# A change to a kernel

A Trainium2 kernel in raw Bass. Each change is traced through the code before it is run; then its result is given, and at the end why.

## The inputs

From the reference program:

~~~python
kernel_name = 'mk_macaron_d2_jaxref_r8_c91a48'
~~~

The reference program's inputs, by name, type and shape:

~~~text
L0_attn_x: float32 [2, 1024, 256]
L0_attn_w_qkv: float32 [6144, 256]
L0_attn_w_out: float32 [256, 2048]
L0_ffn_w_gate_up: float32 [2048, 256]
L0_ffn_w_proj: float32 [256, 1024]
L1_attn_W_Q: float32 [256, 256]
L1_attn_W_K: float32 [256, 256]
L1_attn_W_V: float32 [256, 256]
L1_ffn_gate_w: float32 [8, 256]
L1_ffn_gate_b: float32 [8]
L1_ffn_W1: float32 [8, 128, 256]
L1_ffn_W2: float32 [8, 256, 128]
L1_ffn_W3: float32 [8, 128, 256]
L1_ffn_Ws1: float32 [128, 256]
L1_ffn_Ws2: float32 [256, 128]
L1_ffn_Ws3: float32 [128, 256]
~~~

## The kernel

This version passes the check below. Parts that the changes do not touch are left out, as marked.

~~~python
import math
from collections import namedtuple
import numpy as np
import concourse.bass as bass
from concourse import mybir
from concourse.alu_op_type import AluOpType as ALU
B, S, D = 2, 1024, 256
P = 128
TT = S // P
DC = D // P
HALF = 512
NHALF = S // HALF
TPH = HALF // P
# ... lines 14 to 18 left out
NE, EI = 8, 128
NX = NE + 1
QUARTERS = B * NHALF
GAMMA, SCALE_BASE = 0.96875, 64
# ... lines 23 to 25 left out
def shape_tables():
# ... lines 27 to 33 left out
    half = D // 2
    vec = ((np.arange(0, D, 2, dtype=f) + f(0.4 * D)) / f(1.4 * D)).astype(f)
    scale = (vec[None, :] ** (t / f(SCALE_BASE))[:, None]).astype(f)
# ... lines 37 to 39 left out
    down = (f(1.0) / scale).astype(f)
    xpos = np.stack([x.T for x in (cos * scale, sin * scale, cos * down, sin * down)], 1).astype(f).copy()
# ... lines 42 to 49 left out
class Signal:
    def __init__(self, sem, stages, per_pair, per_head, first):
        self.sem, self.stages, self.per_pair, self.per_head, self.first = sem, stages, per_pair, per_head, first
    def at(self, b, n):
        done = 0
        for count, chunk in self.stages:
            if 0 < n <= count:
                return done + ((n - 1) // chunk * B + b) * chunk + (n - 1) % chunk + 1
            done, n = done + B * count, n - count
        raise ValueError(n)
    def before(self, b, stage):
        return sum(B * count for count, _ in self.stages[:stage]) + b * self.stages[stage][0]
# ... lines 62 to 65 left out
def build_program(nc, x, w_qkv, w_out, w_gu, w_proj, W_Q, W_K, W_V, gate_w, gate_b, W1, W2, W3, Ws1, Ws2, Ws3,
# ... lines 67 to 70 left out
    AX = mybir.AxisListType.X
# ... lines 72 to 74 left out
    def sb(name, shape, dt):
        n = size_of[dt]
        for s in shape[1:]:
            n *= s
        t = nc.alloc_sbuf_tensor_at(name, list(shape), dt, offset=place["at"])
        place["at"] += -(-n // 32) * 32
        return t
# ... lines 82 to 85 left out
    X = sb("X", [P, B, TT, D], f32)
# ... lines 87 to 92 left out
    gwT_lo = sb("gwT_lo", [P, DC, NE], fp16)
    gb = sb("gb", [P, NE], f32)
    stats = sb("stats", [P, B, TT, 6], f32)
    mean = sb("mean", [P, B, TT], f32)
    dev = sb("dev", [P, B, TT], f32)
    ve = sb("ve", [P, B, TT], f32)
    rstd = sb("rstd", [P, B, TT], f32)
    w_sq = sb("w_sq", [P, 4 + SQ_PIECES], f32)
    identb = sb("identb", [P, P], bf16)
    ones_all = sb("ones_all", [P, P], f32)
    w_norm = sb("w_norm", [P, 4], f32)
    w_root = sb("w_root", [P, 4], f32)
    w_pow = sb("w_pow", [P, 4], f32)
    w_inv = sb("w_inv", [P, 4], f32)
    w_back = sb("w_back", [P, 4], f32)
    s_scale = sb("s_scale", [P, 1], f32)
    l_sq = sb("l_sq", [P, 2, NX], f32)
# ... lines 110 to 123 left out
    XN = sb("XN", [P, TT, D], f32)
# ... lines 125 to 128 left out
    N_NORM_LOADS = NX + DC
    N_SQUARES = 2 * NX + DC
# ... lines 131 to 149 left out
    def q_tiles(name, dt, of_gu, of_p):
        tiles = []
        for part, groups, at in (("gu", NG_GU, of_gu), ("p", NG_P, of_p)):
            place["at"] = at
            tiles.append(sb(f"{name}_{part}", [P, groups, GROUP] if dt is not f32 or "raw" in name else [P, groups], dt))
        return tiles
# ... lines 156 to 244 left out
    MOE_X = [FFN_X[1] + TT, FFN_X[1] + TT + NX * TT + TT]
    RET_X = MOE_X[0] + NX * TT
    X_STAGES = [(TT, TT), (HEADS * TT, 2 * TT), (TT, TT), (NX * TT, NX * TT), (TT, TT), (NX * TT, NX * TT)]
    LN_X = [FFN_X[0], ATT_X, FFN_X[1], MOE_X[0], RET_X, MOE_X[1]]
    NLN = len(LN_X)
    def x_final(b, l, t):
        if l in (4, NLN):
            return x_added.before(0, l - 1) + TPH * down_no[NX - 1, NHALF * b + t // TPH] + t % TPH + 1
        return x_added.at(b, LN_X[l] - TT + t + 1)
# ... lines 254 to 264 left out
    SLOTS = 2 * TT
# ... lines 266 to 332 left out
    LN_SIDE = {"first": (1, 1), "last": (0, 2), "tail": (0, 2)}
# ... lines 334 to 347 left out
    with ctx:
        def signal(name, per_b=0, per_pair=0, stages=1, per_head=0, first=0):
            parts = [(per_b // stages, per_b // stages)] * stages if isinstance(per_b, int) else per_b
            return Signal(ctx.enter_context(nc.semaphore(name)), parts, per_pair, per_head, first)
        two_banks = [ctx.enter_context(nc.psum_tensor(f"banks{i}", [P, 2 * HALF], f32)) for i in range(4)]
        bank = [two_banks[i // 2][:, (i % 2) * HALF:(i % 2 + 1) * HALF] for i in range(8)]
# ... lines 354 to 361 left out
        setup_T, setup_copied, setup_copied_v = signal("setup_T"), signal("setup_copied"), signal("setup_copied_v")
        x_in = [signal(f"x_in{b}") for b in range(B)]
        x_out = signal("x_out")
        x_added = signal("x_added", X_STAGES, SLOTS, first=B * TT)
        N_LN_STEPS = 6
        ln_stats, ln_step = signal("ln_stats", NLN * TT, stages=NLN), signal("ln_step", NLN * NHALF * N_LN_STEPS, stages=NLN)
        ln_var, ln_rstd = signal("ln_var", NLN * NHALF, stages=NLN), signal("ln_rstd", NLN * NHALF, stages=NLN)
        xn_ready = signal("xn_ready", NLN * TT, stages=NLN)
        xT_psum, xT_hi_done, xT_done = (signal(n, NLN * NHALF * DC, stages=NLN) for n in ("xT_psum", "xT_hi_done", "xT_done"))
        gate_ready, up_ready, silu_done, h_ready, h_hi_done, h_sq_done = (
            signal(n, per_head=NS) for n in ("gate_ready", "up_ready", "silu_done", "h_ready", "h_hi_done", "h_sq_done"))
        h_lo_pool, h_lo_done = signal("h_lo_pool"), signal("h_lo_done")
        lo_before_pool, lo_before_vector = (0, N_POOL_LO), (0, NS - N_POOL_LO)
        sq_added = signal("sq_added", per_head=len(PHASES) * (FT - 1))
# ... lines 376 to 381 left out
        mo_gate, mo_up, mo_silu, mo_h_ready, mo_hi_done, mo_lo_done = (
            signal(n, per_head=QUARTERS * NX) for n in ("mo_gate", "mo_up", "mo_silu", "mo_h_ready", "mo_hi_done", "mo_lo_done"))
        mo_down = signal("mo_down", per_head=2 * QUARTERS * NX)
# ... lines 385 to 424 left out
        UPS = ([(0, 0), (1, 0), (0, 1), (1, 1), (2, 0), (2, 1), (0, 2), (1, 2), (2, 2), (0, 3), (1, 3), (2, 3)]
# ... lines 426 to 428 left out
        NU = len(UPS)
# ... lines 430 to 432 left out
        downs_after, at_down = [], 0
        for i in range(NU):
            count = 0 if i < FIRST_DOWN else 2 if i in TWO_DOWNS else 1
            downs_after.append(range(at_down, at_down + count))
# ... lines 437 to 443 stand in the diff
        LN_AFTER = next(i for i in range(NU) if LAST_OF_FIRST in downs_after[i])
        assert LN_AFTER + 4 < NU
        assert sorted(DOWNS) == sorted(UPS)
        RET_QK = [(m, half) for half in range(NHALF) for m in range(2)]
        N_RET_SPLIT = 5
        MIX_BANK = [(4, 5, 6, 7, 4, 5, 6, 7), (4, 5, 6, 7, 4, 5, 2, 3)]
        SCORES_FIRST, SCORES_LN = 6, 8
# ... lines 451 to 455 left out
        def _(sp):
# ... lines 457 to 465 left out
            sp.dma_start(X[:, 0], x[0].rearrange("(t p) d -> p t d", p=P)).then_inc(x_in[0].sem, 16)
# ... lines 467 to 482 left out
            def load_for_norm(k):
                if k >= 2:
                    sp.wait_ge(l_squared.sem, 2 * (k - 1))
                if k < NX:
                    load_into(k, k)
                    return
                for m, w in enumerate((W_Q, W_K, W_V)):
                    sp.dma_start(moe_raw[:, k % 2, m, :], w[(k - NX) * P:(k - NX + 1) * P]).then_inc(moe_in[k % 2].sem, 16)
            def load_expert(q):
                if q >= 2:
                    sp.wait_ge(mo_wT.sem, 2 * (q - 1))
                else:
                    sp.wait_ge(l_squared.sem, 2 * NX + q + 1)
                load_into(N_NORM_LOADS + q, q % NX)
# ... lines 497 to 501 left out
            sp.dma_start(X[:, 1], x[1].rearrange("(t p) d -> p t d", p=P)).then_inc(x_in[1].sem, 16)
# ... lines 503 to 512 left out
            for p in range(NP):
                n = p // B
                for z in range(SLOTS):
                    block, cols = z // 4, slice(z % 4 * P, (z % 4 + 1) * P)
# ... lines 517 to 538 left out
            sp.wait_ge(x_added.sem, x_added.before(0, 3))
            for m, w in enumerate((W_Q, W_K, W_V)):
                sp.dma_start(r_raw[:, m], w.rearrange("(c p) o -> p c o", p=P)).then_inc(ret_in.sem, 16)
            for q in range(4, 2 * NX):
# ... lines 543 to 547 left out
            for b in range(B):
                dst = out.rearrange("b (h t p) d -> b h p t d", p=P, h=NHALF)[b:b + 1]
                for half in range(NHALF):
                    sp.wait_ge(x_added.sem, x_final(b, NLN, (half + 1) * TPH - 1))
                    sp.dma_start(dst[:, half].rearrange("a p t d -> p (a t) d"),
                                 X[:, b, half * TPH:(half + 1) * TPH, :]).then_inc(x_out.sem, 16)
            sp.wait_ge(x_out.sem, B * NHALF * 16)
        @block.gpsimd
        def _(pool):
            def rsqrt_ln(b, l, half):
                pool.wait_ge(ln_var.sem, ln_var.at(b, NHALF * l + half + 1))
                tiles = slice(half * TPH, (half + 1) * TPH)
                nc.gpsimd.tensor_tensor(rstd[:, b, tiles], ve[:, b, tiles], neg_half[:, tiles], ALU.pow).then_inc(ln_rstd.sem, 1)
            rsqrt_ln(0, 0, 0)
            def ffn(f, l):
                def lo(s):
                    pool.wait_ge(h_hi_done.sem, h_hi_done.in_head(f, s + 1))
                    at = (slice(None), s // FT % NHALF, s % FT, slice(None))
# ... lines 566 to 576 left out
                def rsqrt_rms(phase):
                    pool.wait_ge(ms_ready.sem, ms_ready.in_head(f, phase + 1))
                    tiles = slice(phase % NHALF * TPH, (phase % NHALF + 1) * TPH)
                    nc.gpsimd.tensor_tensor(inv05[:, tiles], ms4[:, tiles], neg_half[:, tiles], ALU.pow).then_inc(inv_ready.sem, 1)
                rsqrt_ln(0, l, 1)
                for s in range(NS):
                    phase, ht = s // FT, s % FT
                    if phase and ht == SQUARES_AFTER:
                        if phase < 3:
                            rsqrt_ln(1, l, phase - 1)
                        else:
                            rsqrt_ln(0, l + 1, 1)
# ... lines 589 to 596 left out
                    if phase == 2 and ht == 4:
                        rsqrt_ln(0, l + 1, 0)
# ... lines 599 to 607 left out
            def rope_lo(j, c):
                r, k = j // 4, QKO[j % 4]
                cols = slice(k % 2 * HALF, (k % 2 + 1) * HALF)
# ... lines 611 to 613 left out
            def attention_pair(body, base):
# ... lines 615 to 628 left out
                for s in range(SLOTS if has_slots(body) else 1):
# ... lines 630 to 643 left out
                    if body == "last" and s == 8:
                        rsqrt_ln(0, 2, 0)
            def attention():
# ... lines 647 to 653 left out
                for half in range(NHALF):
                    rsqrt_ln(1, 1, half)
# ... lines 656 to 661 left out
            def experts(m, l):
                rsqrt_ln(1, l, 0)
                rsqrt_ln(1, l, 1)
                for i, (e, c) in enumerate(UPS):
                    slot = (m * NX + e) % LAG
# ... lines 667 to 669 left out
                    if m == 0 and i == LN_AFTER:
                        rsqrt_ln(0, l + 1, 0)
                        rsqrt_ln(0, l + 1, 1)
            def rotation(b, groups):
                for g in groups:
                    m, half = RET_QK[g]
                    cols = slice(half * HALF, (half + 1) * HALF)
                    pool.wait_ge(r_cosine_even.sem, r_cosine_even.at(b, g + 1))
                    nc.gpsimd.tensor_tensor(rot[:, g % 2, 0, :], rot[:, g % 2, 0, :], rot[:, g % 2, 1, :], ALU.subtract).then_inc(r_even.sem, 1)
                    for n, (which, chunk) in enumerate(((2, 1), (0, 0))):
                        pool.wait_ge(r_qhi.sem, r_qhi.at(b, 2 * g + n + 1))
                        nc.gpsimd.tensor_tensor(rq_lo[:, m, chunk, cols], rot[:, g % 2, which, :], fl(rq_hi[:, m, chunk, cols]),
                                                ALU.subtract).then_inc(r_qlo.sem, 1)
            def retention(b, l):
                of_x, l_next = ((1, l), (0, l + 1))[b]
                if b:
                    for half in range(NHALF):
                        rsqrt_ln(of_x, l_next, half)
                rotation(b, (2, 3))
                for i, (nh, mt, c0) in enumerate(RET_STEPS):
                    pool.wait_ge(r_athi.sem, r_athi.at(b, i + 1))
                    nc.gpsimd.tensor_tensor(at_lo[:, mt, c0:], ra_[:, i % 4, c0:], fl(at_hi[:, mt, c0:]),
                                            ALU.subtract).then_inc(r_atlo.sem, 1)
                if b < B - 1:
                    rotation(b + 1, (0, 1))
            ffn(0, 0)
            attention()
            ffn(1, 2)
            experts(0, 3)
            for half in range(NHALF):
                rsqrt_ln(1, 4, half)
            rotation(0, (0, 1))
            for b in range(B):
                retention(b, 4)
            experts(1, 5)
        @block.scalar
        def _(act):
            copy = ACT.Copy
            def doubled_abs(i):
                act.wait_ge(w_in[i].sem, 16)
                nc.scalar.activation(of_part(q_abs2, i), of_part(raw, i), ACT.Abs, scale=2.0).then_inc(w_abs[i].sem, 1)
            def bf16_of(i):
                nc.scalar.activation(of_part(q_w, i), of_part(raw, i), copy).then_inc(w_bf16[i].sem, 1)
            def scaled(i):
                act.wait_ge(quant_step[i].sem, 2)
                to, scale = of_part(q_scaled, i), of_part(q_scale, i)
                nc.scalar.activation(to, scale.unsqueeze(2).broadcast_to([P, scale.shape[1], GROUP]), copy).then_inc(w_scaled[i].sem, 1)
# ... lines 717 to 732 left out
            def weights_squared(piece):
                m, heads = piece // 4, slice(piece % 4 * HEADS // 4, (piece % 4 + 1) * HEADS // 4)
# ... lines 735 to 800 left out
            def weights_hi(m, src, ready):
                act.wait_ge(w_psum.sem, ready)
                act.wait_ge(w_scales.sem, N_SCALES)
                nc.scalar.activation(aT_hi[:, m].rearrange("p c o -> p (c o)"), src, copy,
                                     scale=w_inv[:, m:m + 1]).then_inc(w_hi_done.sem, 1)
# ... lines 806 to 817 left out
            def attention_pair(body, base):
# ... lines 819 to 822 left out
                def exponentials(z):
# ... lines 824 to 829 left out
                    nc.scalar.activation(Pm[:, k, :], two_banks[z % 2][:], ACT.Exp, bias=nbias[:, z:z + 1],
                                         scale=s_scale[:], accum_out=rsum[:, z:z + 1]).then_inc(exp_done.sem, 1)
# ... lines 832 to 845 left out
                def norm_squares(k):
                    act.wait_ge(moe_in[k % 2].sem, 48 * (k // 2 + 1))
                    raw = moe_raw[:, k % 2]
                    if k < NX:
                        nc.scalar.activation(raw[:, 0:2, :], raw[:, 0:2, :], ACT.Square, accum_out=l_sq[:, 0, k:k + 1]).then_inc(l_squared.sem, 1)
                        nc.scalar.activation(raw[:, 2, :], raw[:, 2, :], ACT.Square, accum_out=l_sq[:, 1, k:k + 1]).then_inc(l_squared.sem, 1)
                    else:
                        nc.scalar.activation(raw, raw, ACT.Square, accum_out=l_sq_r[:, k - NX:k - NX + 1]).then_inc(l_squared.sem, 1)
                def side_work(side):
# ... lines 855 to 862 left out
                    elif side.name == "ln":
                        of_x, l = LN_SIDE[body]
                        ln_hi_part(of_x, l, side.i // DC, side.i % DC, src)
                    elif side.name == "wo":
                        act.wait_ge(wo_psum.sem, of_head(wo_psum, 1))
                        nc.scalar.activation(oT_hi[:].rearrange("p r d -> p (r d)"), src, copy,
                                             scale=w_back[:, 2:3]).then_inc(wo_hi_done.sem, 1)
# ... lines 870 to 913 left out
            def expert_weights_hi(q):
# ... lines 915 to 917 left out
                nc.scalar.activation(w13_hi[q % LAG][:].rearrange("p a c i -> p (a c i)"), bank[6], copy,
                                     scale=l_inv[:, 0:1]).then_inc(mo_whi.sem, 1)
                act.wait_ge(mo_wT.sem, 2 * q + 2)
                nc.scalar.activation(w2_hi[q % LAG][:], bank[7][:, 0:D], copy, scale=l_inv[:, 1:2]).then_inc(mo_whi.sem, 1)
            def experts(m, l):
                q0 = m * NX
                def silu_hi(i):
# ... lines 925 to 928 left out
                    nc.scalar.activation(mo_s[:, i % 2, :], bank[2 * (i % 2)], ACT.Silu, scale=l_back[:, 0:1]).then_inc(mo_silu.sem, 1)
                    act.wait_ge(mo_h_ready.sem, mo_h_ready.in_head(m, i + 1))
                    nc.scalar.activation(mT_hi[:, (q0 + e) % LAG, c, :], mo_h[:, i % 2, :], copy).then_inc(mo_hi_done.sem, 1)
                def logits_copy(b):
                    if b:
                        act.wait_ge(mo_logits.sem, mo_logits.at(b - 1, m + 1))
                    for half in range(NHALF):
                        act.wait_ge(lgT_psum.sem, lgT_psum.at(b, m * NHALF + half + 1))
                        nc.scalar.activation(lgT[:, half * HALF:(half + 1) * HALF], bank[4 + 2 * b + half][0:NE, :], copy,
                                             scale=w_back[0:NE, 3:4]).then_inc(lgT_copied.sem, 1)
# ... lines 939 to 941 left out
                for i in range(NU):
# ... lines 943 to 951 left out
                    if m == 0 and i == NU - 2:
# ... lines 953 to 959 left out
            def retention_weights_hi(part):
                act.wait_ge(ret_in.sem, 16 * 3)
                if part == 2:
                    nc.scalar.activation(r_hi[:, part], r_raw[:, part], copy, scale=l_inv[:, 2:3]).then_inc(r_hi_done.sem, 1)
                    return
                raw = r_raw[:, part].rearrange("p c (i two) -> p c i two", two=2)
                for odd in range(2):
                    nc.scalar.activation(r_hi[:, part, :, odd * P:(odd + 1) * P], raw[:, :, :, odd], copy,
                                         scale=l_inv[:, 2:3]).then_inc(r_hi_done.sem, 1)
            def rotation(b, groups):
                for g in groups:
                    m, half = RET_QK[g]
                    for n, (which, chunk, sig) in enumerate(((2, 1, r_odd), (0, 0, r_even))):
                        act.wait_ge(sig.sem, sig.at(b, g + 1))
                        nc.scalar.activation(rq_hi[:, m, chunk, half * HALF:(half + 1) * HALF], rot[:, g % 2, which, :],
                                             copy).then_inc(r_qhi.sem, 1)
            def retention(b, l):
                def v_hi(t):
                    act.wait_ge(r_v_ready.sem, r_v_ready.at(b, t + 1))
                    nc.scalar.activation(rv_hi[:, t, :], bank[4 + t % 4][:, 0:D], copy).then_inc(r_vhi.sem, 1)
                of_x, l_next = ((1, l), (0, l + 1))[b]
                for t in range(TPH):
# ... lines 982 to 991 stand in the diff
                    act.wait_ge(r_decayed.sem, r_decayed.at(b, i + 1))
                    if i == TPH:
                        act.wait_ge(r_out.sem, r_out.at(b, TPH))
                    nc.scalar.activation(at_hi[:, mt, c0:], ra_[:, i % 4, c0:], copy).then_inc(r_athi.sem, 1)
                ln_hi(of_x, l_next, 1)
                if b < B - 1:
                    rotation(b + 1, (0, 1))
                else:
                    expert_weights_hi(NX)
                    expert_weights_hi(NX + 1)
# ... lines 1002 to 1005 left out
            rotation(0, (0,))
# ... lines 1007 to 1010 left out
        def _(dve):
            nc.disable_value_cache = True
            def ln_statistics(b, l, t):
                if l:
                    dve.wait_ge(x_added.sem, x_final(b, l, t))
                nc.vector.bn_stats(stats[:, b, t, :], X[:, b, t, :]).then_inc(ln_stats.sem, 1)
            def ln_variance(b, l, half):
                step = [(NHALF * l + half) * N_LN_STEPS]
                tiles = slice(half * TPH, (half + 1) * TPH)
                def done(ins):
                    step[0] += 1
                    ins.then_inc(ln_step.sem, 1)
                def joined():
                    dve.wait_ge(ln_step.sem, ln_step.at(b, step[0]))
                mean_e, m2_e, mean_o, m2_o = (stats[:, b, tiles, i] for i in (1, 2, 4, 5))
                mean_, dev_, ve_ = (x[:, b, tiles] for x in (mean, dev, ve))
                dve.wait_ge(ln_stats.sem, ln_stats.at(b, l * TT + (half + 1) * TPH))
                done(nc.vector.tensor_tensor(mean_, mean_e, mean_o, ALU.add))
                done(nc.vector.tensor_tensor(dev_, mean_e, mean_o, ALU.subtract))
                done(nc.vector.tensor_tensor(ve_, m2_e, m2_o, ALU.add))
                joined()
                done(nc.vector.tensor_scalar(mean_, mean_, 0.5, None, ALU.mult))
                done(nc.vector.scalar_tensor_tensor(dev_, dev_, 0.25, dev_, ALU.mult, ALU.mult))
                done(nc.vector.tensor_scalar(ve_, ve_, 1.0 / D, LN_EPS, ALU.mult, ALU.add))
                joined()
                nc.vector.tensor_tensor(ve_, ve_, dev_, ALU.add).then_inc(ln_var.sem, 1)
            def ln_normalise(b, l, half, tiles=range(TPH)):
                dve.wait_ge(ln_rstd.sem, ln_rstd.at(b, NHALF * l + half + 1))
                for t in (half * TPH + j for j in tiles):
                    nc.vector.tensor_scalar(XN[:, t, :], X[:, b, t, :], mean[:, b, t:t + 1], rstd[:, b, t:t + 1],
                                            ALU.subtract, ALU.mult).then_inc(xn_ready.sem, 1)
# ... lines 1042 to 1044 left out
            def ln_lo(b, l, half):
                for c in range(DC):
                    ln_lo_part(b, l, half, c, bank[6 + c])
# ... lines 1048 to 1077 left out
            for t in range(TPH):
                ln_statistics(0, 0, t)
            ln_variance(0, 0, 0)
            mask(1)
            ln_normalise(0, 0, 0)
# ... lines 1083 to 1085 left out
            ln_lo(0, 0, 0)
            for n, i in enumerate(GU_BY_V):
                for t in (TPH + 2 * n, TPH + 2 * n + 1):
                    ln_statistics(0, 0, t)
# ... lines 1090 to 1092 left out
            ln_variance(0, 0, 1)
# ... lines 1094 to 1152 left out
            def ffn(f, l):
# ... lines 1154 to 1163 left out
                def lo(s):
                    dve.wait_ge(h_hi_done.sem, h_hi_done.in_head(f, s + 1))
                    at = (slice(None), s // FT % NHALF, s % FT, slice(None))
                    nc.vector.tensor_tensor(hT_lo[at], ff_h[:, s % 3, :], fl(hT_hi[at]), ALU.subtract).then_inc(h_lo_done.sem, 1)
                def mean_squares(phase):
                    dve.wait_ge(sq_psum.sem, sq_psum.in_head(f, phase + 1))
                    tiles = slice(phase % NHALF * TPH, (phase % NHALF + 1) * TPH)
                    nc.vector.tensor_scalar(ms4[:, tiles], bank[5][:, D:D + TPH], 4.0 / FF, 4 * RMS_EPS, ALU.mult, ALU.add).then_inc(ms_ready.sem, 1)
                def add(phase, j):
# ... lines 1173 to 1177 left out
                    nc.vector.scalar_tensor_tensor(X[:, b, t, :], src[:, 0:D], inv05[:, t:t + 1], X[:, b, t, :],
                                                   ALU.mult, ALU.add).then_inc(x_added.sem, 1)
                    ln_statistics(b, l + 1, t)
                for s in range(NS):
# ... lines 1182 to 1188 left out
                    if (f, s) == (0, 0):
                        ln_normalise(0, l, 1)
                    if (f, s) == (0, 4):
                        ln_lo(0, l, 1)
# ... lines 1193 to 1196 left out
                    if phase:
                        if ht == SQUARES_AFTER:
                            mean_squares(phase - 1)
                            if phase < 3:
                                ln_normalise(1, l, phase - 1)
                            else:
                                ln_normalise(0, l + 1, 1)
# ... lines 1204 to 1209 left out
                    if f and s == 0:
                        ln_variance(0, l, 1)
                    if f and s == 1:
                        ln_normalise(0, l, 1)
                    if f and s == 5:
                        ln_lo(0, l, 1)
                    if phase in (1, 2) and ht == 6:
                        ln_lo(1, l, phase - 1)
# ... lines 1218 to 1221 left out
                    if phase == 3:
                        if ht == 1:
                            ln_variance(0, l + 1, 1)
                        if ht == 3:
                            ln_lo(0, l + 1, 0)
                        if ht == 7:
                            ln_lo(0, l + 1, 1)
                    if f == 0 and phase == 1:
                        if ht == 0:
                            dve.wait_ge(x_in[1].sem, 16)
                        if ht < 2:
                            ln_statistics(1, 0, 2 * ht)
                            ln_statistics(1, 0, 2 * ht + 1)
                        if ht >= TPH:
                            ln_statistics(1, 0, ht)
                    if phase in (1, 2) and ht == 1:
                        ln_variance(1, l, phase - 1)
# ... lines 1239 to 1279 left out
            def attention_pair(body, base):
# ... lines 1281 to 1296 left out
                def second_part(side):
# ... lines 1298 to 1306 left out
                    elif side.name == "ln":
                        of_x, l = LN_SIDE[body]
                        ln_lo_part(of_x, l, side.i // DC, side.i % DC, src)
# ... lines 1310 to 1314 left out
                def add_head(side):
                    dve.wait_ge(op_psum.sem, of(op_psum, side.i + 1, side.d))
                    dve.wait_ge(rinv_done.sem, of(rinv_done, side.i // 2 + 1, side.d))
                    for j in range(2):
                        q = 2 * side.i + j
                        t = q % TT
                        of_x = (base + side.d) % B
                        nc.vector.scalar_tensor_tensor(X[:, of_x, t, :], bank[side.bank][:, j * D:(j + 1) * D], rinv[:, q:q + 1],
                                                       X[:, of_x, t, :], ALU.mult, ALU.add).then_inc(x_added.sem, 1)
                        if body in ("last", "tail") and side.d < 0 and q >= TT:
                            ln_statistics(of_x, 2, t)
                for s in range(SLOTS if has_slots(body) else TAIL):
                    if has_slots(body):
                        maximum(s)
                    if body == "first" and s == 0:
                        ln_normalise(1, 1, 0)
# ... lines 1331 to 1344 left out
                    if body == "first" and s in (4, 5):
                        ln_normalise(1, 1, 1, range(2 * (s - 4), 2 * (s - 4) + 2))
                    if body == "last" and s == 7:
                        ln_variance(0, 2, 0)
                    if body == "last" and s == 9:
                        ln_normalise(0, 2, 0)
            def attention():
                def pre(sig, i):
                    return sig.in_pair(0, i)
                def rope_lo(j):
                    k = PRE_QKO[j]
                    part = (slice(None), 0, k // 2, slice(k % 2 * HALF, (k % 2 + 1) * HALF))
# ... lines 1357 to 1367 left out
                ln_variance(1, 1, 0)
                dve.wait_ge(qk_lo.sem, pre(qk_lo, 1))
                rope_add(2, bank[4], pre)
                ln_variance(1, 1, 1)
# ... lines 1372 to 1382 left out
            def router_best(b, m):
# ... lines 1384 to 1392 left out
                bias = gb[:].unsqueeze(1).broadcast_to([P, TT, NE])
# ... lines 1394 to 1402 left out
                done(nc.vector.tensor_tensor(biased, score, bias, ALU.add))
# ... lines 1404 to 1408 left out
            def router_second(b, m):
# ... lines 1410 to 1418 left out
                bias = gb[:].unsqueeze(1).broadcast_to([P, TT, NE])
# ... lines 1420 to 1429 left out
            def experts(m, l):
# ... lines 1431 to 1437 left out
                def add(n):
                    e, c = DOWNS[n]
                    b, half = c // NHALF, c % NHALF
                    for i in range(2):
                        dve.wait_ge(mo_down.sem, mo_down.in_head(m, 2 * n + i + 1))
                        src = bank[down_bank[n] + i]
                        for j in range(2):
                            t = half * TPH + 2 * i + j
                            weight = dw05[:, b, t, e:e + 1] if e < NE else mo_back05[:]
                            nc.vector.scalar_tensor_tensor(X[:, b, t, :], src[:, j * D:(j + 1) * D], weight, X[:, b, t, :],
                                                           ALU.mult, ALU.add).then_inc(x_added.sem, 1)
                            if m == 0 and e == NX - 1:
                                ln_statistics(b, l + 1, t)
                q0 = m * NX
                for half in range(NHALF):
                    ln_variance(1, l, half)
                for i in range(NU):
                    product(i)
                    if i in (0, 1):
                        ln_normalise(1, l, i)
                    if i == 2:
                        router_best(0, m)
                    if i == 3:
                        ln_lo(1, l, 0)
                    if i == 4:
# ... lines 1463 to 1468 stand in the diff
                        router_best(1, m)
                    if i == 11:
                        router_second(1, m)
# ... lines 1472 to 1482 stand in the diff
                        retention_weights_lo((14, 19, 22).index(i))
                for n in TRAILING:
                    add(n)
                    if m == 0 and n == TRAILING[0]:
                        ln_lo(0, l + 1, 1)
            def retention_weights_lo(part):
# ... lines 1489 to 1495 left out
                for odd in range(2):
                    cols = slice(odd * P, (odd + 1) * P)
# ... lines 1498 to 1500 left out
            def rotation(b, groups):
                for g in groups:
                    m, half = RET_QK[g]
                    cols = slice(half * HALF, (half + 1) * HALF)
                    cosine, sine = xpos[:, 2 * m, cols], xpos[:, 2 * m + 1, cols]
                    even, odd, to = bank[2 * (g % 2)], bank[2 * (g % 2) + 1], rot[:, g % 2]
                    if (b, g) == (0, 0):
                        dve.wait_ge(tables_in.sem, 16 * 5)
                    dve.wait_ge(r_odd_ready.sem, r_odd_ready.at(b, g + 1))
                    if g >= 2:
                        dve.wait_ge(r_qlo.sem, r_qlo.at(b, 2 * (g - 1)))
                    elif b:
                        dve.wait_ge(r_qlo.sem, r_qlo.at(b - 1, 8))
                    nc.vector.tensor_tensor(to[:, 1, :], odd, sine, ALU.mult).then_inc(r_sine_odd.sem, 1)
                    dve.wait_ge(r_sine_odd.sem, r_sine_odd.at(b, g + 1))
                    nc.vector.tensor_tensor(odd, odd, cosine, ALU.mult).then_inc(r_cosine_odd.sem, 1)
                    dve.wait_ge(r_even_ready.sem, r_even_ready.at(b, g + 1))
                    nc.vector.tensor_tensor(to[:, 2, :], even, sine, ALU.mult).then_inc(r_sine_even.sem, 1)
                    nc.vector.tensor_tensor(to[:, 0, :], even, cosine, ALU.mult).then_inc(r_cosine_even.sem, 1)
                    dve.wait_ge(r_sine_even.sem, r_sine_even.at(b, g + 1))
                    dve.wait_ge(r_cosine_odd.sem, r_cosine_odd.at(b, g + 1))
                    nc.vector.tensor_tensor(to[:, 2, :], odd, to[:, 2, :], ALU.add).then_inc(r_odd.sem, 1)
            def retention(b, l):
# ... lines 1524 to 1533 left out
                    j0 = nh * HALF + c0 - mt * P
                    nc.vector.scalar_tensor_tensor(ra_[:, i % 4, c0:], bank[i % 4][:, c0:], rs_back[:], decay[:, j0:j0 + HALF - c0],
                                                   ALU.mult, ALU.mult).then_inc(r_decayed.sem, 1)
                def add(t):
                    dve.wait_ge(r_out.sem, r_out.at(b, t + 1))
                    nc.vector.scalar_tensor_tensor(X[:, b, t, :], bank[MIX_BANK[b][t]][:, 0:D], l_back[:, 2:3], X[:, b, t, :],
                                                   ALU.mult, ALU.add).then_inc(x_added.sem, 1)
                    ln_statistics(b, l + 1, t)
                of_x, l_next = ((1, l), (0, l + 1))[b]
                if b:
                    for half in range(NHALF):
                        ln_variance(of_x, l_next, half)
                for t in range(TPH):
                    v_lo(t)
                rotation(b, (2,))
                for t in range(TPH, TT):
                    v_lo(t)
                rotation(b, (3,))
                for i in range(RS):
                    decayed(i)
                    if i in (1, 3):
                        ln_normalise(of_x, l_next, i // 2)
                    if i == SCORES_FIRST - 1:
                        for t in range(TPH):
                            add(t)
                    if i == SCORES_LN:
                        ln_lo(of_x, l_next, 0)
                ln_lo(of_x, l_next, 1)
                if b < B - 1:
                    rotation(b + 1, (0, 1))
                for t in range(TPH, TT):
                    add(t)
                    if t >= TPH + 2 and b == B - 1:
                        expert_weights_lo(NX + t - TPH - 2)
            ffn(0, 0)
            attention()
            ffn(1, 2)
            experts(0, 3)
            for half in range(NHALF):
                ln_variance(1, 4, half)
            rotation(0, (0, 1))
            for b in range(B):
                retention(b, 4)
            experts(1, 5)
        @block.tensor
        def _(pe):
            nc.disable_value_cache = False
            def split3(to, hi, lo, rhs_hi, rhs_lo, first, last):
# ... lines 1582 to 1584 left out
            def transpose_part(b, l, half, c, to):
                for j in range(TPH):
                    t = half * TPH + j
                    if c == 0:
                        pe.wait_ge(xn_ready.sem, xn_ready.at(b, l * TT + t + 1))
                    last = nc.tensor.transpose(to[:, j * P:(j + 1) * P], XN[:, t, c * P:(c + 1) * P], ident[:])
                last.then_inc(xT_psum.sem, 1)
            def transpose_x(b, l, half):
                for c in range(DC):
                    transpose_part(b, l, half, c, bank[6 + c])
# ... lines 1595 to 1622 left out
            def x_ready(b, l, half):
                pe.wait_ge(xT_done.sem, xT_done.at(b, l * LN_GROUPS + DC * (half + 1)))
            def ffn(f, l):
# ... lines 1626 to 1630 left out
                def up(s):
                    phase, ht = s // FT, s % FT
                    b, half = PHASES[phase]
                    if ht == 0:
                        x_ready(b, l, half)
# ... lines 1636 to 1647 left out
                def squares(phase):
                    pe.wait_ge(sq_added.sem, sq_added.in_head(f, (phase + 1) * (FT - 1)))
                    if phase:
                        pe.wait_ge(x_added.sem, x_added.before(0, l) + TPH * phase)
# ... lines 1652 to 1655 left out
                def down(phase, j):
                    n, half, rows = phase * TPH + j, phase % NHALF, slice(j * P, (j + 1) * P)
                    to = bank[4 + j % 2]
                    if phase == len(PHASES) - 1:
                        to = bank[END_BANKS[f][j]]
                        if j == 1 and f == 0:
                            x_ready(0, l + 1, 1)
                    if n >= 2 and (phase < len(PHASES) - 1 or j == 0):
                        pe.wait_ge(x_added.sem, x_added.before(0, l) + n - 1)
# ... lines 1665 to 1681 left out
                for s in range(NS):
# ... lines 1683 to 1687 left out
                    if s == (4 if f else 3):
                        if f:
                            pe.wait_ge(x_added.sem, x_added.before(0, l))
# ... lines 1691 to 1697 left out
                    if phase == 3 and ht == 6:
                        x_ready(0, l + 1, 0)
# ... lines 1700 to 1715 left out
                else:
                    x_ready(0, l + 1, 1)
# ... lines 1718 to 1732 left out
            def project(b, j, to, order=QKO):
                r, m, half = j // 4, order[j % 4] // 2, order[j % 4] % 2
                head = slice(r * HD, (r + 1) * HD)
# ... lines 1736 to 1739 left out
            def values(b, i, to):
                for t in (2 * i, 2 * i + 1):
                    half, rows = t // TPH, slice(t % TPH * P, (t % TPH + 1) * P)
# ... lines 1743 to 1746 left out
            def attention_pair(body, base):
# ... lines 1748 to 1751 left out
                def scores_of(z):
                    r, q = z // TT, slice(z % TT * P, (z % TT + 1) * P)
# ... lines 1754 to 1759 left out
                    for half in range(NHALF):
                        if body == "first" and z < 2 and half == 0:
                            continue
                        cols = slice(half * HALF, (half + 1) * HALF)
# ... lines 1764 to 1766 left out
                def times_v(part, d):
                    w, quarter = part // 4, part % 4
                    hw = slice(w // 2 * HD, (w // 2 + 1) * HD)
# ... lines 1770 to 1782 left out
                def bank_free(after):
                    name, d, i = after
                    if name == "op":
                        pe.wait_ge(x_added.sem, of(x_added, 2 * (i + 1), d))
# ... lines 1787 to 1792 left out
                    elif name == "ln":
                        of_x, l = LN_SIDE[body]
                        pe.wait_ge(xT_done.sem, xT_done.at(of_x, l * LN_GROUPS + i + 1))
                    else:
                        pe.wait_ge(wo_lo_done.sem, of_head(wo_lo_done, 1, d))
                def side_work(side):
                    to, d, i = bank[side.bank], side.d, side.i
                    bank_free(side.after)
                    if side.name == "qk":
                        pe.wait_ge(w_lo_done.sem, of_head(w_lo_done, W_ORDER.index(QKO[i % 4] // 2) + 1, d))
                        if body == "first" and d:
                            x_ready(1, 1, QKO[i % 4] % 2)
# ... lines 1805 to 1811 left out
                    elif side.name == "ln":
                        of_x, l = LN_SIDE[body]
                        transpose_part(of_x, l, i // DC, i % DC, to)
# ... lines 1815 to 1821 left out
                    else:
# ... lines 1823 to 1826 left out
                        for j in range(2):
                            q = slice((2 * (i % 2) + j) * P, (2 * (i % 2) + j + 1) * P)
# ... lines 1829 to 1838 left out
            def attention():
                def pre(sig, i):
                    return sig.in_pair(0, i)
                x_ready(0, 1, 0)
# ... lines 1843 to 1846 left out
                pe.wait_ge(x_added.sem, x_added.before(0, 1))
# ... lines 1848 to 1850 left out
                x_ready(0, 1, 1)
# ... lines 1852 to 1854 left out
                for z in range(2):
                    q, cols = slice(z * P, (z + 1) * P), slice(0, HALF)
# ... lines 1857 to 1876 left out
            def experts(m, l):
                q0, x0 = m * NX, x_added.before(0, l)
                def up(i):
# ... lines 1880 to 1883 left out
                    if e == 0 and b:
                        x_ready(b, l, half)
# ... lines 1886 to 1892 left out
                def down(n):
# ... lines 1894 to 1898 left out
                    if n == LATE_DOWNS[0]:
                        pe.wait_ge(mo_wlo.sem, 2 * (q0 + WEIGHTS_AFTER[17] + 1))
                    if n == LATE_DOWNS[1]:
                        pe.wait_ge(mo_wlo.sem, 2 * (q0 + WEIGHTS_AFTER[20] + 1))
                    if n == LATE_DOWNS[2]:
                        pe.wait_ge(mo_wlo.sem, 2 * (q0 + WEIGHTS_AFTER[24] + 1))
                    for i in range(2):
                        if down_before[n] is not None:
                            pe.wait_ge(x_added.sem, x0 + 4 * down_before[n] + 2 * (i + 1))
                        for j in range(2):
                            rows = slice((2 * i + j) * P, (2 * i + j + 1) * P)
                            last = split3(bank[down_bank[n] + i][:, j * D:(j + 1) * D], mT_hi[:, slot, c, rows], mT_lo[:, slot, c, rows],
# ... lines 1911 to 1923 left out
                x_ready(0, l, 1)
                pe.wait_ge(gw_split.sem, 2)
                for i in range(NU):
                    up(i)
                    if i == 0:
                        pe.wait_ge(x_added.sem, x0)
# ... lines 1930 to 1935 left out
                    if i == 5:
                        x_ready(1, l, 0)
# ... lines 1938 to 1940 left out
                    if i == 7:
                        x_ready(1, l, 1)
# ... lines 1943 to 1949 left out
                    if i == 20:
                        pe.wait_ge(x_added.sem, x0 + 4 * (LATE_DOWNS[0] + 1))
                    if i == 24:
                        pe.wait_ge(x_added.sem, x0 + 4 * (LATE_DOWNS[1] + 1))
                    if i in WEIGHTS_AFTER:
                        expert_weights(q0 + WEIGHTS_AFTER[i])
# ... lines 1956 to 1973 stand in the diff
                        pe.wait_ge(r_odd.sem, r_odd.at(b, g - 1))
                    elif b:
                        pe.wait_ge(r_decayed.sem, r_decayed.at(b - 1, RS - 2 + 2 * g))
                    for chunk, sig in ((1, r_odd_ready), (0, r_even_ready)):
                        cols = slice(chunk * P, (chunk + 1) * P)
                        for c in range(DC):
                            last = split3(bank[2 * (g % 2) + chunk], r_hi[:, m, c, cols], r_lo[:, m, c, cols],
                                          x16[:, b, c, half, 0, :], x16[:, b, c, half, 1, :], c == 0, c == DC - 1)
                        last.then_inc(sig.sem, 1)
            def retention(b, l):
                def values_of(t):
                    if t >= 4:
                        pe.wait_ge(r_vlo.sem, r_vlo.at(b, t - 3))
                    elif b:
                        pe.wait_ge(x_added.sem, x_added.before(b, l) - 3 + t)
                    if t == 2:
                        x_ready(b, l, 1)
                    half, rows = t // TPH, slice(t % TPH * P, (t % TPH + 1) * P)
# ... lines 1992 to 1995 left out
                def scores(i):
# ... lines 1997 to 2003 left out
                    keys, cols = slice(mt * P, (mt + 1) * P), slice(nh * HALF + c0, (nh + 1) * HALF)
# ... lines 2005 to 2008 left out
                def mix(t):
# ... lines 2010 to 2012 left out
                    elif t < TPH + 2:
                        pe.wait_ge(x_added.sem, x_added.at(b, RET_X + t - 3))
                    elif t == TPH + 2 and b < B - 1:
                        x_ready(of_x, l_next, 1)
                    else:
                        pe.wait_ge(r_decayed.sem, r_decayed.at(b, RS))
                    q = slice(t % TPH * P, (t % TPH + 1) * P)
# ... lines 2020 to 2024 left out
                of_x, l_next = ((1, l), (0, l + 1))[b]
                if b == 0:
                    pe.wait_ge(x_added.sem, x_added.before(b, l) - 4)
                for t in range(TPH):
                    values_of(t)
                rotation(b, (2,))
                for t in range(TPH, TT):
                    values_of(t)
                rotation(b, (3,))
                for i in range(SCORES_FIRST):
# ... lines 2035 to 2037 left out
                for i in range(SCORES_FIRST, SCORES_LN):
                    scores(i)
                pe.wait_ge(x_added.sem, x_added.at(b, RET_X + TPH))
                transpose_x(of_x, l_next, 0)
                for i in range(SCORES_LN, RS):
                    scores(i)
                x_ready(of_x, l_next, 0)
                transpose_x(of_x, l_next, 1)
                if b < B - 1:
                    rotation(b + 1, (0, 1))
                for t in range(TPH, TT):
                    mix(t)
                    if t >= TPH + 2 and b == B - 1:
                        if t == TPH + 2:
                            x_ready(of_x, l_next, 1)
                        expert_weights(NX + t - TPH - 2)
# ... lines 2054 to 2057 left out
            rotation(0, (0, 1))
# ... lines 2059 to 2077 left out
~~~

## The check

Each version is built for the chip and then run in the instruction-level simulator with its race detector on. The run must end, and the outputs must be finite and agree with the reference within bounds. A version can fail by a data race, a semaphore race, a deadlock, NaN or inf, wrong values, a read of memory that it has not written, or a refusal by the build. The simulator fills memory that was never written with NaN and refuses most reads of bytes that still belong to an earlier tile. The race detector takes semaphore waits and drains, with what follows from them, as order. Queue order serves between TensorE's matmuls and transposes, except in the row-tile case below; on another engine it does not order a compute instruction's write after an earlier compute instruction's read, whatever the distance. It also counts as data races, when nothing orders them, two engines on one PSUM bank and 32-partition quadrant, reads included; two matmuls from different row tiles of one tiling mode into one bank and quadrant; and two Pool instructions in which different Q7 cores both read or both write the same 16 partitions, the cores being counted from each operand's start partition. A wait on an engine's compute instruction covers its earlier compute instructions. Most reads of SBUF or PSUM bytes last written under another tensor's name are refused, padding included.

## Change 1, to the kernel above

~~~diff
--- before.py
+++ after.py
@@ -437,7 +437,7 @@
             at_down += count
         TRAILING = range(at_down, NU)
         LATE_DOWNS = [downs_after[i][1] for i in TWO_DOWNS]
-        down_bank = [6 if n in LATE_DOWNS else 2 if n == NU - 1 else 4 for n in range(NU)]
+        down_bank = [6 if n in LATE_DOWNS else 4 for n in range(NU)]
         down_before = [max([k for k in range(n) if down_bank[k] == down_bank[n]], default=None) for n in range(NU)]
         WEIGHTS_AFTER = {0: 2, 7: 3, 13: 4, 15: 5, 17: 6, 20: 7, 24: 8}
         LAST_OF_FIRST = down_no[NX - 1, 1]
@@ -982,10 +982,9 @@
                     v_hi(t)
                 if b == 0:
                     rotation(b, (1,))
-                rotation(b, (2,))
                 for t in range(TPH, TT):
                     v_hi(t)
-                rotation(b, (3,))
+                rotation(b, (2, 3))
                 for i, (nh, mt, c0) in enumerate(RET_STEPS):
                     if i == SCORES_LN:
                         ln_hi(of_x, l_next, 0)
@@ -1463,6 +1462,9 @@
                         router_second(0, m)
                     if i == 6:
                         ln_lo(1, l, 1)
+                    if m == 0 and i == NU - 1:
+                        ln_lo(0, l + 1, 0)
+                        ln_normalise(0, l + 1, 1, range(2, TPH))
                     for n in downs_after[i]:
                         add(n)
                     if i == 10:
@@ -1472,11 +1474,9 @@
                     if m == 0 and i == LN_AFTER:
                         for half in range(NHALF):
                             ln_variance(0, l + 1, half)
-                    if m == 0 and LN_AFTER < i <= LN_AFTER + 4:
+                    if m == 0 and LN_AFTER < i <= LN_AFTER + 3:
                         k = i - LN_AFTER - 1
                         ln_normalise(0, l + 1, k // 2, range(2 * (k % 2), 2 * (k % 2) + 2))
-                    if m == 0 and i == NU - 1:
-                        ln_lo(0, l + 1, 0)
                     if i in WEIGHTS_AFTER:
                         expert_weights_lo(q0 + WEIGHTS_AFTER[i])
                     if m == 0 and i in (14, 19, 22):
@@ -1956,18 +1956,16 @@
                     if m == 0 and i == NU - 2:
                         pe.wait_ge(x_added.sem, x0 + 4 * (LATE_DOWNS[3] + 1))
                         transpose_x(0, l + 1, 0)
+                if m == 0:
+                    x_ready(0, l + 1, 0)
+                    transpose_x(0, l + 1, 1)
                 for n in TRAILING:
                     down(n)
-                    if m == 0 and n == TRAILING[0]:
-                        x_ready(0, l + 1, 0)
-                        transpose_x(0, l + 1, 1)
             def rotation(b, groups):
                 for g in groups:
                     m, half = RET_QK[g]
                     if (b, g) == (0, 0):
                         pe.wait_ge(r_lo_done.sem, N_RET_SPLIT)
-                    if (b, g) == (0, 1):
-                        pe.wait_ge(x_added.sem, x_added.before(0, 4))
                     if g % 2 == 0:
                         x_ready(b, 4, half)
                     if g >= 2:
~~~

### Trace

Step 1. The hunks, in the diff's order.
- `down_bank`: the last down, n = NU - 1, moves from the pair 2 and 3 to the pair 4 and 5. `down_before` is derived from it.
- ScalarE `retention`: `rotation(b, (2,))` moves behind `v_hi` of tiles 4 to 7. Touches `rq_hi`, `r_qhi`, `r_vhi`.
- VectorE `experts`: for m = 0 and i = NU - 1, `ln_lo(0, l + 1, 0)` moves ahead of the adds, and `ln_normalise` of half 1, tiles 2 and 3, is placed there.
- VectorE: the spread normalisation takes three trips instead of four, and the old `ln_lo` goes.
- TensorE `experts`: `x_ready(0, l + 1, 0)` and `transpose_x(0, l + 1, 1)` move ahead of all trailing downs. Banks 6 and 7, `xT_psum`.
- TensorE `rotation`: the wait on `x_added.before(0, 4)` for (b, g) = (0, 1) goes.

Step 2. Numbers. NX = 9 and QUARTERS = 4, so 36 pairs are processed and NU = 36, given `sorted(DOWNS) == sorted(UPS)`. Each `add(n)` makes four `x_added` increments (i in 0, 1; j in 0, 1). Stage 3 therefore gives 2 * 72 = 144 = 36 * 4 increments. `x_added.before(0, 4)` is the count after all 36 adds of the first expert block; `before(0, 4) - 4` is the count after `add(34)`.

Step 3. Does `down` itself stay ordered inside the block? For n = 35, `down_before` is now the latest earlier down on bank 4, where before it was None (no earlier down had bank 2). `pe.wait_ge(x_added.sem, x0 + 4 * down_before[n] + 2 * (i + 1))` waits, for i = 0, until two adds of that down are made, which read `bank[4]`, and for i = 1 until all four. TensorE thus overwrites 4 and 5 only after their readers. That wait closes the write of down 35.

Step 4. The normalisation. With k = 0, 1, 2 the trips handle half 0 tiles 0 and 1, half 0 tiles 2 and 3, half 1 tiles 0 and 1. The fourth, half 1 tiles 2 and 3, runs at i = 35. Since `assert LN_AFTER + 4 < NU`, trip LN_AFTER + 3 is at most 34, so `xn_ready` still counts in tile order. The earlier TensorE read of XN tiles 6 and 7, the transposes of batch 1, precedes `ln_lo(1, l, 1)` at i = 6 on VectorE, which depends on those transposes. No conflict.

Step 5. Can the earlier `ln_lo` deadlock? TensorE transposes half 0 at i = 34, then issues `up(35)` and later the wait `x_ready(0, l + 1, 0)`. VectorE at i = 35 does `product(35)`, then `ln_lo` of half 0, then the normalisation. It needs `up(35)`, the silu and the high part from ScalarE, all of whose TensorE sources are issued before the wait. ScalarE must already have finished the silu of 35 before the half 1 high part in the old order, because the old `ln_lo` also followed `product(35)` and came before the half 1 transpose. After the loop VectorE does `add(TRAILING[0])` and then `ln_lo(0, l + 1, 1)`, whose transpose is now issued even earlier. No cycle. The ScalarE lines 953 to 959 are left out, but that argument does not need them.

Step 6. Does the early half 1 transpose overwrite something in 6 and 7? Half 0's readers are covered by `x_ready(0, l + 1, 0)`, which waits for both chunks of `xT_done`. The late downs of bank 6 were waited for at i = 34 with `x0 + 4 * (LATE_DOWNS[3] + 1)`. The lo write to `x16[:, 0]` still comes after `product(35)`, so after every up that reads it. Closed.

Step 7. The ScalarE reorder. `v_hi(4)` needs `r_v_ready`, from TensorE's `values_of(4)`, which waits for `r_vlo.at(b, 1)` and stands behind TensorE's rotation 2. Rotation 2 on TensorE waits for `r_odd.at(b, 1)`, made by VectorE for g = 0. VectorE's rotation 2 waits for `r_qlo.at(b, 2)`, and rotation 3 for `r_qlo.at(b, 4)`; both belong to groups 0 and 1, whose `r_qhi` ScalarE produces before. Nothing before `v_lo(7)` on VectorE waits for the `r_qhi` of group 2. Pool simply runs group 2 later. It proceeds.

Step 8. The removed wait. In `rotation(0, (0, 1))`, g = 1 writes `bank[2]` and `bank[3]`. Their last users are now those of `up(35)`, since silu reads `bank[2 * (i % 2)]` with i = 35. For g = 0 TensorE waits with `x_ready(b, 4, half)`, half 0, on VectorE's `ln_lo(0, 4, 0)`, which comes after `product(35)` on that queue, and a wait on an engine's compute instruction covers its earlier compute instructions. The product in turn follows the silu. Banks 0 to 3 are free, so this removal closes as far as these banks go.

Step 9. But who now protects banks 4 and 5 from the next writer? TensorE's next writes there are in `retention(0, 4)`. `values_of(t)` writes bank 4 + t % 4 (its matmul lines are left out, but ScalarE's `v_hi` reads `bank[4 + t % 4][:, 0:D]` for tile t). For b = 0 and t = 0 neither `if t >= 4` nor `elif b` applies, so no printed wait stands in the function. The wait in front is `pe.wait_ge(x_added.sem, x_added.before(b, l) - 4)`, unchanged. It is met when `add(34)` is finished. With the old map that was enough, since down 35 sat in 2 and 3, and g = 1's wait on the whole `before(0, 4)` covered those.

Step 10. With the new map `add(35)` reads `src = bank[down_bank[n] + i]`, that is bank 4 for i = 0 and bank 5 for i = 1, in four `scalar_tensor_tensor` instructions after the count that TensorE waits for. Is there another path to order them? `r_lo_done` comes from VectorE's weight splits at i = 14, 19 and 22. The `xT_done` wait of group 0 covers `ln_lo` at i = 35, before the trailing adds. `x_ready(b, l, 1)` comes only at t = 2, after tiles 0 and 1 have been written, and reaches `ln_lo(0, 4, 1)` right after `add(TRAILING[0])`. Groups 0 and 1 wait for no `r_odd`, because that wait is under `g >= 2`, and the `elif b` wait does not apply for b = 0. The removed line was the only printed wait, ahead of `values_of(0)`, for all of `add(35)`.

Step 11. So the matmul of `values_of(0)` into bank 4 is unordered with VectorE's reads of bank 4 in `add(35)`; the same holds for tile 1 and bank 5. All rows are in the same quadrants. The Trainium skill's page on PSUM says a TensorE write and a VectorE read on one bank and quadrant at once are a collision that hardware does not arbitrate, with wrong data for the reader. TensorE queue order does not help, the other party being VectorE.

Step 12. Weighing. The inner `down` waits, the moved normalisation, the early transpose and the ScalarE reorder all close. The gap at the start of retention holds on every schedule as an absent order: the count is four short of covering the last down, now in banks 4 and 5. Wrong values could follow on some timing, but the race detector should meet the unordered pair first. The four left-out lines of `values_of`, 1992 to 1995, are the only place a hidden wait could stand. The forecast is a data race on PSUM bank 4.

Verdict before the run: it fails with a data race (chance of passing: 4 in 100).

### Result

The version failed with a data race.

~~~text
PsumBankConflict: PSUM bank conflict (core 0): PE WRITE(banks2) and the earlier DVE READ(banks2) both use PSUM bank 4, partitions 0-31, and nothing orders them: the earlier instruction is DVE instruction #1984 and engine PE is only synchronized with DVE instructions through #1980.
Prior Instruction I-11315 : DVE TensorScalarPtr wait:S[mo_down]>=71 out=[dt.float32@X_51_set+3072:[[4096, 128], [1, 256]]] in=[dt.float32@banks2_set:[[1024, 128], [1, 256]], dt.float32@mo_back05_85_set:[[1, 128], [1, 1]], dt.float32@X_51_set+3072:[[4096, 128], [1, 256]]] op0=AluOpType.mult reverse0=False op1=AluOpType.add reverse1=False apply_transpose=False is_tensor_scalar_addr=False is_scalar_tensor_tensor=True is_tensor_tensor_scan=False negate_second_output=False  update:S[x_added]++1
Current Instruction I-21860 :  PE Matmult wait:S[x_added]>=428 out=[dt.float32@banks2_set:[[1024, 128], [1, 256]]] in=[dt.float16@r_hi_162_set+1024:[[1536, 128], [1, 256]], dt.float16@x16_52_set:[[8192, 128], [1, 128]]] start_tensor_calc=True stop_tensor_calc=False tile_size=(128, 128) tile_position=(0, 0) 
~~~

## Trying a fix

Steps 9 to 11 found it. PE's `x_added` wait of 428 is 432 - 4, so DVE #1984, the first instruction of `add(35)` (`mo_down` 71 = 2 * 35 + 1), stays uncovered on bank 4. Waiting for 432 before `values_of(0)` covers banks 4 and 5 and leaves rotation 1 free.

~~~diff
--- before.py
+++ after.py
@@ -2023,5 +2023,5 @@
                 of_x, l_next = ((1, l), (0, l + 1))[b]
                 if b == 0:
-                    pe.wait_ge(x_added.sem, x_added.before(b, l) - 4)
+                    pe.wait_ge(x_added.sem, x_added.before(b, l))
                 for t in range(TPH):
                     values_of(t)
~~~

The wait now counts all four adds of down 35, so both banks are read before values of tiles 0 and 1 overwrite them. It cannot deadlock: TensorE has issued down 35 and rotations 0 and 1, and VectorE's `add(35)` precedes its own rotations. No `x_added` increment beyond 432 is due before these values. The remaining risk is a second fault hidden behind the first, in the early transpose or the ScalarE reorder; both close on the printed lines. Chance of passing: 90 in 100.

The patched version passed the check.

The pass confirms that waiting for all of `before(0, 4)` ends the conflict, and no second fault showed; the patched version was not run on a chip. The patch cures the fault. It keeps every hunk. `values_of(0)` writes only bank 4, so it needs only the two adds of down 35 that read bank 4; the patch makes it wait also for the two that read bank 5, which `values_of(1)` needs. The forecast says both risks "close on the printed lines", but the order up, silu, product and ScalarE's lines 953 to 959 are left out. The pass tested the hunks only together.

## Why change 1 failed

The deciding rule is that two engines on one PSUM bank and quadrant need an order; it is in the check, the message and the Trainium skill's page on PSUM. In the passing kernel down 35 used banks 2 and 3, and the (0, 1) wait, ahead of `rotation` g = 1, covered all of `add(35)`. Hardware does not arbitrate a TensorE write against a VectorE read, so a chip would be harmed wherever the two accesses overlap in time.

The trace in hindsight. Steps 9 and 10 decided it: a count four short of covering `add(35)`, now in banks 4 and 5, and no other printed wait ahead of `values_of(0)`.

Step 12 is false in "are the only place a hidden wait could stand": the body of `split3` and TensorE's lines after `rotation(0, (0, 1))` are left out too. The message settles that none of them orders the pair.

Steps 5, 6 and 8 rest on left-out lines of `product`, and 5 and 8 also of `silu_hi`, for the order up, silu, product. The patched version keeps the moved normalisation, the early half 1 transpose, the ScalarE reorder and the removed wait, and it passed. That bears out the outcomes of steps 4 to 8 for the check, though not each left-out line they rest on.

To carry over. When a PSUM bank map is changed and a wait on the same counter is dropped, list each bank's next writer and recount whether the wait in front of it includes the moved reader's increments. A wait written as the total minus one step's increments is safe only while that last step uses other banks or quadrants, or other waits or drains, with what follows from them, cover it.
